# A change to a kernel

A Trainium2 kernel in Tile for eight cores. Each change is traced through the code before it is run; then its result is given, and at the end why.

## The inputs

From the reference program:

~~~python
kernel_name = 'mk_flamingo_gated_d1_seqx_r8_65349a'
~~~

The reference program's inputs, by name, type and shape, before any split over the cores:

~~~text
x: bfloat16 [32, 128, 128]
ctx_1024: bfloat16 [32, 128, 128]
mask_BxS2_ff0: bfloat16 [32, 128]
g_xattn: bfloat16 [1]
g_ffn: bfloat16 [1]
L0_xattn_wq: bfloat16 [128, 128]
L0_xattn_bq: bfloat16 [128]
L0_xattn_wk: bfloat16 [128, 128]
L0_xattn_bk: bfloat16 [128]
L0_xattn_wv: bfloat16 [128, 128]
L0_xattn_bv: bfloat16 [128]
L0_xattn_wo: bfloat16 [128, 128]
L0_xattn_bo: bfloat16 [128]
L0_ffn_gate_w: bfloat16 [128, 8]
L0_ffn_w1: bfloat16 [8, 128, 512]
L0_ffn_w3: bfloat16 [8, 128, 512]
L0_ffn_w2: bfloat16 [8, 512, 128]
~~~

## The kernel

This version passes the check below.

~~~python
import numpy as np
import ml_dtypes
import concourse.bass as bass
from concourse import mybir
from concourse.libnrt import PhysicalAddress, get_dma_mask_from_physical, logical_to_physical_core_id
AX = ("core_a", "core_b", "hbm")
BF = mybir.dt.bfloat16
F32 = mybir.dt.float32
U32 = mybir.dt.uint32
ALU = mybir.AluOpType
ACT = mybir.ActivationFunctionType
NB, S, D, H, DK, E, F = 4, 128, 128, 16, 8, 8, 512
NC = F // 128
def input_shard_spec():
    return {"x": (AX, None, None), "ctx_1024": (AX, None, None), "mask_BxS2_ff0": (AX, None)}
def send_mask(src, dst):
    full = get_dma_mask_from_physical(src, dst)
    engines = [i for i in range(16) if full >> i & 1]
    if len(engines) > 8:
        engines = engines[::2]
    return sum(1 << i for i in engines)
def constants():
    i = np.arange(128)
    window = (np.abs(i[:, None] - i[None, :]) <= 32) | (i[:, None] < 16) | (i[None, :] < 16)
    keep = window.astype(np.float32)
    cb = np.concatenate([np.eye(128), keep], 1).astype(ml_dtypes.bfloat16)
    hm = ((i[:, None] // 8) % 4 == np.arange(4)[None, :]).astype(np.float32)
    io = np.tile(np.arange(8, dtype=np.float32), (128, 1))
    cf = np.concatenate([np.eye(128, dtype=np.float32), hm, io], 1).astype(np.float32)
    return cb, cf
def kernel(tc, ins, outs):
    nc = tc.nc
    out = outs[0]
    ov = out.rearrange("(r b) t d -> b t r d", b=NB)
    cb_np, cf_np = constants()
    cb_d, cf_d = nc.inline_tensor(cb_np, name="const_bf"), nc.inline_tensor(cf_np, name="const_f32")
    V, A, P, T, SP = nc.vector, nc.scalar, nc.gpsimd, nc.tensor, nc.sync
    with (
        tc.sbuf_pool(name="const", bufs=1) as cst,
        tc.sbuf_pool(name="work", bufs=3) as wk,
        tc.psum_pool(name="big", bufs=5) as pbig,
        tc.psum_pool(name="misc", bufs=3) as pmisc,
    ):
        def sb(shape, dt, name):
            return cst.tile(shape, dt, name=name)
        X = [sb([128, 2, D], BF, f"X{h}") for h in range(2)]
        C = sb([128, NB, D], BF, "C")
        CB, CF = sb([128, 256], BF, "CB"), sb([128, 140], F32, "CF")
        WQ, WK, WV, WO = (sb([128, 128], BF, n) for n in ("WQ", "WK", "WV", "WO"))
        GW, MK = sb([128, 8], BF, "GW"), sb([128, NB], BF, "MK")
        BQ, BK, BV = (sb([128, 1], BF, n) for n in ("BQ", "BK", "BV"))
        BO, GG = sb([1, 128], BF, "BO"), sb([128, 2], BF, "GG")
        W1, W3 = sb([128, E, F], BF, "W1"), sb([128, E, F], BF, "W3")
        W2 = sb([128, E, NC, D], BF, "W2")
        xv = ins["x"].rearrange("b t d -> t b d")
        SP.dma_start(out=X[0][:], in_=xv[:, 0:2])
        A.dma_start(out=C[:], in_=ins["ctx_1024"].rearrange("b t d -> t b d"))
        SP.dma_start(out=CB[:], in_=cb_d[:])
        A.dma_start(out=WK[:], in_=ins["L0_xattn_wk"][:])
        P.dma_start(out=BK[:], in_=ins["L0_xattn_bk"][:].unsqueeze(1))
        SP.dma_start(out=X[1][:], in_=xv[:, 2:4])
        A.dma_start(out=WV[:], in_=ins["L0_xattn_wv"][:])
        SP.dma_start(out=WQ[:], in_=ins["L0_xattn_wq"][:])
        P.dma_start(out=MK[:], in_=ins["mask_BxS2_ff0"].rearrange("b s -> s b"))
        SP.dma_start(out=BQ[:], in_=ins["L0_xattn_bq"][:].unsqueeze(1))
        SP.dma_start(out=CF[:], in_=cf_d[:])
        P.dma_start(out=GG[:, 0:1], in_=ins["g_xattn"][:].unsqueeze(0).broadcast_to([128, 1]))
        P.dma_start(out=GG[:, 1:2], in_=ins["g_ffn"][:].unsqueeze(0).broadcast_to([128, 1]))
        SP.dma_start(out=WO[:], in_=ins["L0_xattn_wo"][:])
        SP.dma_start(out=BV[:], in_=ins["L0_xattn_bv"][:].unsqueeze(1))
        SP.dma_start(out=BO[:], in_=ins["L0_xattn_bo"][:].unsqueeze(0))
        SP.dma_start(out=GW[:], in_=ins["L0_ffn_gate_w"][:])
        for lo, hi in ((0, 2), (2, 8)):
            SP.dma_start(out=W1[:, lo:hi], in_=ins["L0_ffn_w1"][lo:hi].rearrange("e d f -> d e f"))
            SP.dma_start(out=W3[:, lo:hi], in_=ins["L0_ffn_w3"][lo:hi].rearrange("e d f -> d e f"))
            SP.dma_start(out=W2[:, lo:hi], in_=ins["L0_ffn_w2"][lo:hi].rearrange("e (p c) d -> p e c d", c=NC))
        IDB, WM = CB[:, 0:128], CB[:, 128:256]
        IDF, HM, IOT = CF[:, 0:128], CF[:, 128:132], CF[:, 132:140]
        HALF, ONES, warm = sb([128, 2], F32, "HALF"), sb([1, 128], BF, "ONES"), sb([128, 2], F32, "warm")
        V.memset(HALF[:], -0.5)
        V.memset(ONES[:], 1.0)
        A.activation(warm[:], HALF[:], ACT.Exp)
        CT, XT = sb([128, NB, 128], BF, "CT"), sb([128, NB, 128], BF, "XT")
        KT, QT = sb([128, NB, 128], BF, "KT"), sb([128, NB, 128], BF, "QT")
        QX, VX = sb([128, NB, 4, 128], BF, "QX"), sb([128, NB, H, DK + 1], BF, "VX")
        XN = sb([128, NB, D], BF, "XN")
        st, mv, rs = sb([128, NB, 6], F32, "st"), sb([128, NB, 2], F32, "mv"), sb([128, NB], F32, "rs")
        TG, EM, TGH = sb([128, 2], F32, "TG"), sb([128, NB], F32, "EM"), sb([128, 1], F32, "TGH")
        def rstd(dst, var):
            P.tensor_scalar(dst, var, 1e-5, None, ALU.add)
            P.tensor_tensor(dst, dst, HALF[:, 0:dst.shape[1]], ALU.pow)
        for h in range(2):
            for b in (2 * h, 2 * h + 1):
                V.bn_stats(st[:, b], X[h][:, b - 2 * h])
                V.bn_aggr(mv[:, b], st[:, b])
            rstd(rs[:, 2 * h:2 * h + 2], mv[:, 2 * h:2 * h + 2, 1])
        ct_ps = pmisc.tile([128, NB, 128], BF, name="ct_ps", tag="m")
        for b in range(NB):
            T.transpose(ct_ps[:, b], C[:, b], IDB)
        A.copy(CT[:], ct_ps[:])
        k_ps = pbig.tile([128, NB, 128], F32, name="k_ps", tag="b")
        T.matmul(k_ps[:], WK[:], CT[:], start=True, stop=True)
        A.activation(KT[:], k_ps[:], ACT.Identity, bias=BK[:])
        for h in range(2):
            hb = slice(2 * h, 2 * h + 2)
            xt_ps = pmisc.tile([128, 2, 128], BF, name="xt_ps", tag="m")
            for b in (2 * h, 2 * h + 1):
                V.tensor_scalar(XN[:, b], X[h][:, b - 2 * h], mv[:, b, 0:1], rs[:, b:b + 1], ALU.subtract, ALU.mult)
                T.transpose(xt_ps[:, b - 2 * h], XN[:, b], IDB)
            V.tensor_copy(XT[:, hb], xt_ps[:])
            q_ps = pbig.tile([128, 2, 128], F32, name="q_ps", tag="b")
            T.matmul(q_ps[:], WQ[:], XT[:, hb], start=True, stop=True)
            A.activation(QT[:, hb], q_ps[:], ACT.Identity, bias=BQ[:])
            for v in range(4):
                V.tensor_scalar(QX[:, hb, v], QT[:, hb], HM[:, v:v + 1], None, ALU.mult)
        A.activation(EM[:], MK[:], ACT.Exp)
        v_ps = pbig.tile([128, NB, 128], F32, name="v_ps", tag="b")
        for b in range(NB):
            T.matmul(v_ps[:, b], CT[:, b], WV[:], start=True, stop=True)
        for b in range(NB):
            V.tensor_scalar(VX[:, b, :, 0:DK], v_ps[:, b].rearrange("p (h k) -> p h k", h=H), EM[:, b:b + 1], None, ALU.mult)
        P.tensor_copy(VX[:, :, :, DK], EM[:].unsqueeze(2).broadcast_to([128, NB, H]))
        X1, BVB = sb([128, NB, D], F32, "XRES"), sb([128, 128], BF, "BVB")
        BR, WOF, GWF = sb([128, 128], F32, "BR"), sb([128, 128], F32, "WOF"), sb([128, 8], F32, "GWF")
        def residual():
            A.activation(TG[:], GG[:], ACT.Tanh)
            P.tensor_scalar(TGH[:], TG[:, 1:2], 0.5, None, ALU.mult)
            P.tensor_copy(BVB[:], BV[:].broadcast_to([128, 128]))
            P.tensor_copy(WOF[:], WO[:])
            P.tensor_copy(GWF[:], GW[:])
            b_ps = pmisc.tile([128, 128], F32, name="b_ps", tag="m")
            T.matmul(b_ps[:], BVB[:], WO[:], start=True, stop=False)
            T.matmul(b_ps[:], ONES[:], BO[:], start=False, stop=True)
            V.tensor_scalar(BR[:], b_ps[:], TG[:, 0:1], None, ALU.mult)
            for h in range(2):
                P.tensor_tensor(X1[:, 2 * h:2 * h + 2], X[h][:], BR[:].unsqueeze(1).broadcast_to([128, 2, 128]), ALU.add)
        RD = sb([128, NB, H], F32, "RD")
        ACC, ACC2 = sb([128, NB, D], F32, "ACC"), sb([128, NB, D], F32, "ACC2")
        NT, GWT = sb([128, NB, 128], BF, "NT"), sb([128, NB, E], F32, "GWT")
        PT = {}
        last_exp = None
        def scores(b):
            nonlocal last_exp
            PT[b] = wk.tile([128, 4, 4, 128], BF, name="PT")
            for g in range(4):
                s_ps = pbig.tile([128, 4, 128], F32, name="s_ps", tag="b")
                rows = slice(32 * g, 32 * g + 32)
                T.matmul(s_ps[:], KT[rows, b], QX[rows, b], start=True, stop=True)
                last_exp = A.activation(PT[b][:, g], s_ps[:], ACT.Exp, scale=float(1.0 / np.sqrt(DK)))
                V.tensor_tensor(PT[b][:, g], PT[b][:, g], WM.unsqueeze(1).broadcast_to([128, 4, 128]), ALU.mult)
        def attend(b):
            fp = pmisc.tile([128, 512], F32, name="fp", tag="m")
            o_ps = fp[:, 0:144].rearrange("p (h k) -> p h k", h=H)
            ot_ps, w_ps, n_ps, l_ps = fp[:, 144:272], fp[:, 272:400], fp[:, 0:128], fp[:, 400:408]
            for h in range(H):
                T.matmul(o_ps[:, h], PT[b][:, h // 4, h % 4], VX[:, b, h], start=True, stop=True)
            V.reciprocal(RD[:, b], o_ps[:, :, DK])
            O = wk.tile([128, H, DK], F32, name="O")
            V.tensor_tensor(O[:], o_ps[:, :, 0:DK], RD[:, b].unsqueeze(2).broadcast_to([128, H, DK]), ALU.mult)
            T.transpose(ot_ps, O[:].rearrange("p h k -> p (h k)"), IDF)
            OT = wk.tile([128, 128], F32, name="OT")
            V.tensor_copy(OT[:], ot_ps)
            T.matmul(w_ps, OT[:], WOF[:], start=True, stop=True)
            V.scalar_tensor_tensor(ACC[:, b], w_ps, TG[:, 0:1], X1[:, b], ALU.mult, ALU.add)
            st2, mv2, rs2 = (wk.tile([128, n], F32, name=f"ln{n}") for n in (6, 2, 1))
            V.bn_stats(st2[:], ACC[:, b])
            V.bn_aggr(mv2[:], st2[:])
            rstd(rs2[:], mv2[:, 1:2])
            N2 = wk.tile([128, 128], F32, name="N2")
            V.tensor_scalar(N2[:], ACC[:, b], mv2[:, 0:1], rs2[:], ALU.subtract, ALU.mult)
            T.transpose(n_ps, N2[:], IDF)
            V.tensor_copy(NT[:, b], n_ps)
            NTF = wk.tile([128, 128], F32, name="NTF")
            V.tensor_copy(NTF[:], n_ps)
            T.matmul(l_ps, NTF[:], GWF[:], start=True, stop=True)
            lg, top = wk.tile([128, 8], F32, name="lg"), wk.tile([128, 8], F32, name="top")
            idx, idf = wk.tile([128, 8], U32, name="idx"), wk.tile([128, 2], F32, name="idf")
            V.tensor_copy(lg[:], l_ps)
            V.max(top[:], lg[:])
            V.max_index(idx[:], top[:], lg[:])
            P.tensor_copy(idf[:], idx[:, 0:2])
            dl, th, ww = (wk.tile([128, n], F32, name=nm) for n, nm in ((1, "dl"), (1, "th"), (2, "ww")))
            P.tensor_tensor(dl[:], top[:, 0:1], top[:, 1:2], ALU.subtract)
            A.activation(th[:], dl[:], ACT.Tanh, scale=0.5)
            P.tensor_scalar(ww[:, 0:1], th[:], 1.0, TGH[:], ALU.add, ALU.mult)
            P.tensor_tensor(ww[:, 1:2], TG[:, 1:2], ww[:, 0:1], ALU.subtract)
            g0, g1 = wk.tile([128, 8], F32, name="g0"), wk.tile([128, 8], F32, name="g1")
            P.tensor_scalar(g0[:], IOT, idf[:, 0:1], ww[:, 0:1], ALU.is_equal, ALU.mult)
            P.tensor_scalar(g1[:], IOT, idf[:, 1:2], ww[:, 1:2], ALU.is_equal, ALU.mult)
            P.tensor_tensor(GWT[:, b], g0[:], g1[:], ALU.add)
        scores(0)
        residual()
        scores(1)
        attend(0)
        scores(2)
        attend(1)
        scores(3)
        attend(2)
        attend(3)
        G = [sb([128, 8, D], BF, f"G{b}") for b in range(NB)]
        for b in range(NB):
            P.memset(G[b][:], 0.0)
        R = cst.tile([128, NB, D], BF, name="R")
        with tc.collective(replica_groups=[list(range(8))], shared_outs=[g[:] for g in G], sems=NB) as cc:
            for b in range(NB):
                for e in range(E):
                    h1 = pbig.tile([128, NC, 128], F32, name="h1", tag="b")
                    h3 = pbig.tile([128, NC, 128], F32, name="h3", tag="b")
                    w1v = W1[:, e].rearrange("d (p c) -> d c p", c=NC)
                    w3v = W3[:, e].rearrange("d (p c) -> d c p", c=NC)
                    for c in range(NC):
                        T.matmul(h1[:, c], w1v[:, c], NT[:, b], start=True, stop=True)
                    for c in range(NC):
                        T.matmul(h3[:, c], w3v[:, c], NT[:, b], start=True, stop=True)
                    sl = wk.tile([128, NC, 128], BF, name="sl")
                    with tc.issue_after(last_exp.ins):
                        A.activation(sl[:], h1[:], ACT.Silu)
                    hh = wk.tile([128, NC, 128], BF, name="hh")
                    V.tensor_tensor(hh[:], h3[:], sl[:], ALU.mult)
                    y = pmisc.tile([128, 128], F32, name="y", tag="m")
                    for c in range(NC):
                        T.matmul(y[:], hh[:, c], W2[:, e, c], start=(c == 0), stop=(c == NC - 1))
                    if e % 2 == 0:
                        V.scalar_tensor_tensor(ACC[:, b], y[:], GWT[:, b, e:e + 1], ACC[:, b], ALU.mult, ALU.add)
                    else:
                        ya = wk.tile([128, 128], F32, name="ya")
                        dst = ACC2[:, b] if e == 1 else ya[:]
                        A.activation(dst, y[:], ACT.Copy, scale=GWT[:, b, e:e + 1])
                        if e > 1:
                            P.tensor_tensor(ACC2[:, b], ACC2[:, b], ya[:], ALU.add)
                V.tensor_tensor(R[:, b], ACC[:, b], ACC2[:, b], ALU.add)
                for arm in tc.SwitchCoreId([mybir.EngineType.Pool]):
                    rank = arm.logical % 8
                    if rank == 0:
                        cc.wait_entry_barrier(synchronizes=[G[b][:]])
                        P.tensor_copy(G[b][:, 0, :], R[:, b])
                        cc.wait_inc(cc.sems[b], 7 * 8, acquire=[G[b][:]])
                    else:
                        root = logical_to_physical_core_id(arm.logical - rank, arm.node_id_4, trn_type="TRN2")
                        pa = PhysicalAddress.from_phys(root, node_id=arm.node_id_4)
                        cc.remote_dma(G[b][:, rank, :], R[:, b], remote_sem=cc.sems[b], pid=pa.pnc,
                                      routing_id=pa.rid, dma_engine_mask=send_mask(arm.pa.phys, root))
                SP.dma_start(out=ov[b], in_=G[b][:])
~~~

## The check

Each version is built for the chip and then run in the instruction-level simulator with its race detector on. The run must end, and the outputs must be finite and agree with the reference within bounds. A version can fail by a data race, a semaphore race, a deadlock, NaN or inf, wrong values, a read of memory that it has not written, or a refusal by the build. The simulator fills memory that was never written with NaN and refuses most reads of bytes that still belong to an earlier tile. Tile gives a tile its slot at its first write; tiles of one tag take their slots in the order in which the code first writes them, while other ready work may be reordered; a deadlock over slots is found when the kernel is built.

## Change 1, to the kernel above

~~~diff
--- before.py
+++ after.py
@@ -22,12 +22,40 @@
 def constants():
     i = np.arange(128)
     window = (np.abs(i[:, None] - i[None, :]) <= 32) | (i[:, None] < 16) | (i[None, :] < 16)
-    keep = window.astype(np.float32)
-    cb = np.concatenate([np.eye(128), keep], 1).astype(ml_dtypes.bfloat16)
+    neg = np.where(window, 0.0, -1e30)
+    cb = np.concatenate([np.eye(128), neg], 1).astype(ml_dtypes.bfloat16)
     hm = ((i[:, None] // 8) % 4 == np.arange(4)[None, :]).astype(np.float32)
     io = np.tile(np.arange(8, dtype=np.float32), (128, 1))
     cf = np.concatenate([np.eye(128, dtype=np.float32), hm, io], 1).astype(np.float32)
     return cb, cf
+class Plan:
+    def __init__(self, slots, hop=0.18):
+        self.ops, self.slots, self.hop = [], slots, hop
+    def op(self, key, eng, us, deps, fn, acq=(), rel=()):
+        self.ops.append((key, eng, us, tuple(deps), fn, tuple(acq), tuple(rel)))
+    def run(self, start):
+        end, free, left = dict(start), {}, list(self.ops)
+        pools = {t: [0.0] * n for t, n in self.slots.items()}
+        while left:
+            best = None
+            for i, (key, eng, us, deps, fn, acq, rel) in enumerate(left):
+                if any(d not in end for d in deps):
+                    continue
+                if any(len(pools[t]) < acq.count(t) for t in acq):
+                    continue
+                t0 = max([free.get(eng, 0.0)] + [end[d] + self.hop for d in deps]
+                         + [sorted(pools[t])[acq.count(t) - 1] + self.hop for t in acq])
+                if best is None or t0 < best[0] - 1e-9:
+                    best = (t0, i)
+            t0, i = best
+            key, eng, us, deps, fn, acq, rel = left.pop(i)
+            for t in acq:
+                pools[t].remove(min(pools[t]))
+            end[key] = free[eng] = t0 + us
+            for t in rel:
+                pools[t].append(end[key])
+            fn()
+        return end
 def kernel(tc, ins, outs):
     nc = tc.nc
     out = outs[0]
@@ -74,8 +102,9 @@
             SP.dma_start(out=W1[:, lo:hi], in_=ins["L0_ffn_w1"][lo:hi].rearrange("e d f -> d e f"))
             SP.dma_start(out=W3[:, lo:hi], in_=ins["L0_ffn_w3"][lo:hi].rearrange("e d f -> d e f"))
             SP.dma_start(out=W2[:, lo:hi], in_=ins["L0_ffn_w2"][lo:hi].rearrange("e (p c) d -> p e c d", c=NC))
-        IDB, WM = CB[:, 0:128], CB[:, 128:256]
+        IDB, NEG = CB[:, 0:128], CB[:, 128:256]
         IDF, HM, IOT = CF[:, 0:128], CF[:, 128:132], CF[:, 132:140]
+        G = [sb([128, 8, D], BF, f"G{b}") for b in range(NB)]
         HALF, ONES, warm = sb([128, 2], F32, "HALF"), sb([1, 128], BF, "ONES"), sb([128, 2], F32, "warm")
         V.memset(HALF[:], -0.5)
         V.memset(ONES[:], 1.0)
@@ -86,158 +115,206 @@
         XN = sb([128, NB, D], BF, "XN")
         st, mv, rs = sb([128, NB, 6], F32, "st"), sb([128, NB, 2], F32, "mv"), sb([128, NB], F32, "rs")
         TG, EM, TGH = sb([128, 2], F32, "TG"), sb([128, NB], F32, "EM"), sb([128, 1], F32, "TGH")
+        X1, BVB = sb([128, NB, D], F32, "XRES"), sb([128, 128], BF, "BVB")
+        BR, WOF, GWF = sb([128, 128], F32, "BR"), sb([128, 128], F32, "WOF"), sb([128, 8], F32, "GWF")
+        RD = sb([128, NB, H], F32, "RD")
+        ACC, ACC2 = sb([128, NB, D], F32, "ACC"), sb([128, NB, D], F32, "ACC2")
+        NT, GWT = sb([128, NB, 128], BF, "NT"), sb([128, NB, E], F32, "GWT")
+        PT = [sb([128, 4, 4, 128], BF, f"PT{b}") for b in range(NB)]
+        R = sb([128, NB, D], BF, "R")
+        SCALE = float(1.0 / np.sqrt(DK))
+        t = {}
+        plan = Plan({"b": 5, "m": 3})
+        op = plan.op
         def rstd(dst, var):
             P.tensor_scalar(dst, var, 1e-5, None, ALU.add)
             P.tensor_tensor(dst, dst, HALF[:, 0:dst.shape[1]], ALU.pow)
-        for h in range(2):
+        def psum(key, pool, tag, shape, dt=F32):
+            t[key] = pool.tile(shape, dt, name=key.rstrip("0123456789_"), tag=tag)
+            return t[key]
+        def bn(h):
             for b in (2 * h, 2 * h + 1):
                 V.bn_stats(st[:, b], X[h][:, b - 2 * h])
+            for b in (2 * h, 2 * h + 1):
                 V.bn_aggr(mv[:, b], st[:, b])
-            rstd(rs[:, 2 * h:2 * h + 2], mv[:, 2 * h:2 * h + 2, 1])
-        ct_ps = pmisc.tile([128, NB, 128], BF, name="ct_ps", tag="m")
-        for b in range(NB):
-            T.transpose(ct_ps[:, b], C[:, b], IDB)
-        A.copy(CT[:], ct_ps[:])
-        k_ps = pbig.tile([128, NB, 128], F32, name="k_ps", tag="b")
-        T.matmul(k_ps[:], WK[:], CT[:], start=True, stop=True)
-        A.activation(KT[:], k_ps[:], ACT.Identity, bias=BK[:])
+        def xn(h):
+            for b in (2 * h, 2 * h + 1):
+                V.tensor_scalar(XN[:, b], X[h][:, b - 2 * h], mv[:, b, 0:1], rs[:, b:b + 1], ALU.subtract, ALU.mult)
+        def xt(h):
+            p = psum(f"xt{h}", pmisc, "m", [128, 2, 128], BF)
+            for b in (2 * h, 2 * h + 1):
+                T.transpose(p[:, b - 2 * h], XN[:, b], IDB)
+        def qx(h):
+            hb = slice(2 * h, 2 * h + 2)
+            for v in range(4):
+                V.tensor_scalar(QX[:, hb, v], QT[:, hb], HM[:, v:v + 1], None, ALU.mult)
+        def ct():
+            p = psum("ct", pmisc, "m", [128, NB, 128], BF)
+            for b in range(NB):
+                T.transpose(p[:, b], C[:, b], IDB)
+        def vmm():
+            p = psum("v", pbig, "b", [128, NB, 128])
+            for b in range(NB):
+                T.matmul(p[:, b], CT[:, b], WV[:], start=True, stop=True)
+        def vx():
+            for b in range(NB):
+                V.tensor_scalar(VX[:, b, :, 0:DK], t["v"][:, b].rearrange("p (h k) -> p h k", h=H), EM[:, b:b + 1], None, ALU.mult)
+        def brow():
+            p = psum("br", pmisc, "m", [128, 128])
+            T.matmul(p[:], BVB[:], WO[:], start=True, stop=False)
+            T.matmul(p[:], ONES[:], BO[:], start=False, stop=True)
+        op("bn0", "V", 0.6, ["x0"], lambda: bn(0))
+        op("rs0", "P", 0.6, ["bn0"], lambda: rstd(rs[:, 0:2], mv[:, 0:2, 1]))
+        op("ct", "T", 0.5, ["c"], ct, ["m"])
+        op("CT", "A", 0.5, ["ct"], lambda: A.copy(CT[:], t["ct"][:]), (), ["m"])
+        op("k", "T", 0.45, ["CT"], lambda: T.matmul(psum("k", pbig, "b", [128, NB, 128])[:], WK[:], CT[:], start=True, stop=True), ["b"])
+        op("KT", "A", 0.55, ["k"], lambda: A.activation(KT[:], t["k"][:], ACT.Identity, bias=BK[:]), (), ["b"])
+        op("bn1", "V", 0.6, ["x1"], lambda: bn(1))
+        op("xn0", "V", 0.45, ["rs0"], lambda: xn(0))
+        op("rs1", "P", 0.6, ["bn1"], lambda: rstd(rs[:, 2:4], mv[:, 2:4, 1]))
+        op("EM", "A", 0.1, ["KT"], lambda: A.activation(EM[:], MK[:], ACT.Exp))
+        op("TG", "A", 0.1, ["EM"], lambda: A.activation(TG[:], GG[:], ACT.Tanh))
         for h in range(2):
             hb = slice(2 * h, 2 * h + 2)
-            xt_ps = pmisc.tile([128, 2, 128], BF, name="xt_ps", tag="m")
-            for b in (2 * h, 2 * h + 1):
-                V.tensor_scalar(XN[:, b], X[h][:, b - 2 * h], mv[:, b, 0:1], rs[:, b:b + 1], ALU.subtract, ALU.mult)
-                T.transpose(xt_ps[:, b - 2 * h], XN[:, b], IDB)
-            V.tensor_copy(XT[:, hb], xt_ps[:])
-            q_ps = pbig.tile([128, 2, 128], F32, name="q_ps", tag="b")
-            T.matmul(q_ps[:], WQ[:], XT[:, hb], start=True, stop=True)
-            A.activation(QT[:, hb], q_ps[:], ACT.Identity, bias=BQ[:])
-            for v in range(4):
-                V.tensor_scalar(QX[:, hb, v], QT[:, hb], HM[:, v:v + 1], None, ALU.mult)
-        A.activation(EM[:], MK[:], ACT.Exp)
-        v_ps = pbig.tile([128, NB, 128], F32, name="v_ps", tag="b")
-        for b in range(NB):
-            T.matmul(v_ps[:, b], CT[:, b], WV[:], start=True, stop=True)
-        for b in range(NB):
-            V.tensor_scalar(VX[:, b, :, 0:DK], v_ps[:, b].rearrange("p (h k) -> p h k", h=H), EM[:, b:b + 1], None, ALU.mult)
-        P.tensor_copy(VX[:, :, :, DK], EM[:].unsqueeze(2).broadcast_to([128, NB, H]))
-        X1, BVB = sb([128, NB, D], F32, "XRES"), sb([128, 128], BF, "BVB")
-        BR, WOF, GWF = sb([128, 128], F32, "BR"), sb([128, 128], F32, "WOF"), sb([128, 8], F32, "GWF")
-        def residual():
-            A.activation(TG[:], GG[:], ACT.Tanh)
-            P.tensor_scalar(TGH[:], TG[:, 1:2], 0.5, None, ALU.mult)
-            P.tensor_copy(BVB[:], BV[:].broadcast_to([128, 128]))
-            P.tensor_copy(WOF[:], WO[:])
-            P.tensor_copy(GWF[:], GW[:])
-            b_ps = pmisc.tile([128, 128], F32, name="b_ps", tag="m")
-            T.matmul(b_ps[:], BVB[:], WO[:], start=True, stop=False)
-            T.matmul(b_ps[:], ONES[:], BO[:], start=False, stop=True)
-            V.tensor_scalar(BR[:], b_ps[:], TG[:, 0:1], None, ALU.mult)
-            for h in range(2):
-                P.tensor_tensor(X1[:, 2 * h:2 * h + 2], X[h][:], BR[:].unsqueeze(1).broadcast_to([128, 2, 128]), ALU.add)
-        RD = sb([128, NB, H], F32, "RD")
-        ACC, ACC2 = sb([128, NB, D], F32, "ACC"), sb([128, NB, D], F32, "ACC2")
-        NT, GWT = sb([128, NB, 128], BF, "NT"), sb([128, NB, E], F32, "GWT")
-        PT = {}
-        last_exp = None
+            if h == 1:
+                op("xn1", "V", 0.45, ["rs1"], lambda: xn(1))
+            op(f"xt{h}", "T", 0.25, [f"xn{h}"], lambda h=h: xt(h), ["m"])
+            op(f"XT{h}", "V", 0.2, [f"xt{h}"], lambda h=h, hb=hb: V.tensor_copy(XT[:, hb], t[f"xt{h}"][:]), (), ["m"])
+            op(f"q{h}", "T", 0.3, [f"XT{h}"], lambda h=h, hb=hb: T.matmul(psum(f"q{h}", pbig, "b", [128, 2, 128])[:], WQ[:], XT[:, hb], start=True, stop=True), ["b"])
+            op(f"QT{h}", "A", 0.36, [f"q{h}", "KT"], lambda h=h, hb=hb: A.activation(QT[:, hb], t[f"q{h}"][:], ACT.Identity, bias=BQ[:]), (), ["b"])
+            op(f"qx{h}", "V", 0.8, [f"QT{h}"], lambda h=h: qx(h))
+        def smask(b, g):
+            T.matmul(psum(f"s{b}_{g}", pbig, "b", [128, 4, 128])[:], IDB, NEG.unsqueeze(1).broadcast_to([128, 4, 128]), start=True, stop=False)
         def scores(b):
-            nonlocal last_exp
-            PT[b] = wk.tile([128, 4, 4, 128], BF, name="PT")
             for g in range(4):
-                s_ps = pbig.tile([128, 4, 128], F32, name="s_ps", tag="b")
                 rows = slice(32 * g, 32 * g + 32)
-                T.matmul(s_ps[:], KT[rows, b], QX[rows, b], start=True, stop=True)
-                last_exp = A.activation(PT[b][:, g], s_ps[:], ACT.Exp, scale=float(1.0 / np.sqrt(DK)))
-                V.tensor_tensor(PT[b][:, g], PT[b][:, g], WM.unsqueeze(1).broadcast_to([128, 4, 128]), ALU.mult)
-        def attend(b):
-            fp = pmisc.tile([128, 512], F32, name="fp", tag="m")
-            o_ps = fp[:, 0:144].rearrange("p (h k) -> p h k", h=H)
-            ot_ps, w_ps, n_ps, l_ps = fp[:, 144:272], fp[:, 272:400], fp[:, 0:128], fp[:, 400:408]
-            for h in range(H):
-                T.matmul(o_ps[:, h], PT[b][:, h // 4, h % 4], VX[:, b, h], start=True, stop=True)
-            V.reciprocal(RD[:, b], o_ps[:, :, DK])
-            O = wk.tile([128, H, DK], F32, name="O")
-            V.tensor_tensor(O[:], o_ps[:, :, 0:DK], RD[:, b].unsqueeze(2).broadcast_to([128, H, DK]), ALU.mult)
-            T.transpose(ot_ps, O[:].rearrange("p h k -> p (h k)"), IDF)
-            OT = wk.tile([128, 128], F32, name="OT")
-            V.tensor_copy(OT[:], ot_ps)
-            T.matmul(w_ps, OT[:], WOF[:], start=True, stop=True)
-            V.scalar_tensor_tensor(ACC[:, b], w_ps, TG[:, 0:1], X1[:, b], ALU.mult, ALU.add)
-            st2, mv2, rs2 = (wk.tile([128, n], F32, name=f"ln{n}") for n in (6, 2, 1))
-            V.bn_stats(st2[:], ACC[:, b])
-            V.bn_aggr(mv2[:], st2[:])
-            rstd(rs2[:], mv2[:, 1:2])
-            N2 = wk.tile([128, 128], F32, name="N2")
-            V.tensor_scalar(N2[:], ACC[:, b], mv2[:, 0:1], rs2[:], ALU.subtract, ALU.mult)
-            T.transpose(n_ps, N2[:], IDF)
-            V.tensor_copy(NT[:, b], n_ps)
-            NTF = wk.tile([128, 128], F32, name="NTF")
-            V.tensor_copy(NTF[:], n_ps)
-            T.matmul(l_ps, NTF[:], GWF[:], start=True, stop=True)
-            lg, top = wk.tile([128, 8], F32, name="lg"), wk.tile([128, 8], F32, name="top")
-            idx, idf = wk.tile([128, 8], U32, name="idx"), wk.tile([128, 2], F32, name="idf")
-            V.tensor_copy(lg[:], l_ps)
-            V.max(top[:], lg[:])
-            V.max_index(idx[:], top[:], lg[:])
-            P.tensor_copy(idf[:], idx[:, 0:2])
-            dl, th, ww = (wk.tile([128, n], F32, name=nm) for n, nm in ((1, "dl"), (1, "th"), (2, "ww")))
-            P.tensor_tensor(dl[:], top[:, 0:1], top[:, 1:2], ALU.subtract)
-            A.activation(th[:], dl[:], ACT.Tanh, scale=0.5)
-            P.tensor_scalar(ww[:, 0:1], th[:], 1.0, TGH[:], ALU.add, ALU.mult)
-            P.tensor_tensor(ww[:, 1:2], TG[:, 1:2], ww[:, 0:1], ALU.subtract)
-            g0, g1 = wk.tile([128, 8], F32, name="g0"), wk.tile([128, 8], F32, name="g1")
-            P.tensor_scalar(g0[:], IOT, idf[:, 0:1], ww[:, 0:1], ALU.is_equal, ALU.mult)
-            P.tensor_scalar(g1[:], IOT, idf[:, 1:2], ww[:, 1:2], ALU.is_equal, ALU.mult)
-            P.tensor_tensor(GWT[:, b], g0[:], g1[:], ALU.add)
-        scores(0)
-        residual()
-        scores(1)
-        attend(0)
-        scores(2)
-        attend(1)
-        scores(3)
-        attend(2)
-        attend(3)
-        G = [sb([128, 8, D], BF, f"G{b}") for b in range(NB)]
-        for b in range(NB):
-            P.memset(G[b][:], 0.0)
-        R = cst.tile([128, NB, D], BF, name="R")
+                T.matmul(t[f"s{b}_{g}"][:], KT[rows, b], QX[rows, b], start=False, stop=True)
+        def attn_ops(b):
+            for g in range(4):
+                op(f"mask{b}{g}", "T", 0.3, ["KT"], lambda g=g: smask(b, g), ["b"])
+            op(f"sc{b}", "T", 0.5, [f"mask{b}{g}" for g in range(4)] + [f"qx{b // 2}", "KT"], lambda: scores(b))
+            for g in range(4):
+                op(f"exp{b}{g}", "A", 0.48, [f"sc{b}", "TG"], lambda g=g: A.activation(PT[b][:, g], t[f"s{b}_{g}"][:], ACT.Exp, scale=SCALE), (), ["b"])
+        def attend_ops(b):
+            w = {}
+            def pv():
+                fp = psum(f"fp{b}", pmisc, "m", [128, 512])
+                w["o"] = fp[:, 0:144].rearrange("p (h k) -> p h k", h=H)
+                w["ot"], w["w"], w["n"], w["l"] = fp[:, 144:272], fp[:, 272:400], fp[:, 0:128], fp[:, 400:408]
+                for h in range(H):
+                    T.matmul(w["o"][:, h], PT[b][:, h // 4, h % 4], VX[:, b, h], start=True, stop=True)
+            def tile(n, shape, dt=F32):
+                w[n] = wk.tile(shape, dt, name=n)
+                return w[n][:]
+            k = f"exp{b}3"
+            def seq(name, eng, us, fn, extra=(), acq=(), rel=()):
+                nonlocal k
+                op(f"{name}{b}", eng, us, [k, *extra], fn, acq, rel)
+                k = f"{name}{b}"
+            seq("pv", "T", 0.6, pv, ["VX"], ["m"])
+            seq("rd", "V", 0.17, lambda: V.reciprocal(RD[:, b], w["o"][:, :, DK]))
+            seq("O", "V", 0.2, lambda: V.tensor_tensor(tile("O", [128, H, DK]), w["o"][:, :, 0:DK], RD[:, b].unsqueeze(2).broadcast_to([128, H, DK]), ALU.mult))
+            seq("ot", "T", 0.2, lambda: T.transpose(w["ot"], w["O"][:].rearrange("p h k -> p (h k)"), IDF))
+            seq("OT", "V", 0.2, lambda: V.tensor_copy(tile("OT", [128, 128]), w["ot"]))
+            seq("wo", "T", 0.4, lambda: T.matmul(w["w"], w["OT"][:], WOF[:], start=True, stop=True), ["WOF"])
+            seq("x2", "V", 0.27, lambda: V.scalar_tensor_tensor(ACC[:, b], w["w"], TG[:, 0:1], X1[:, b], ALU.mult, ALU.add), ["X1"])
+            seq("st", "V", 0.2, lambda: V.bn_stats(tile("st2", [128, 6]), ACC[:, b]))
+            seq("mv", "V", 0.08, lambda: V.bn_aggr(tile("mv2", [128, 2]), w["st2"][:]))
+            seq("r2", "P", 0.8, lambda: rstd(tile("rs2", [128, 1]), w["mv2"][:, 1:2]))
+            seq("N2", "V", 0.26, lambda: V.tensor_scalar(tile("N2", [128, 128]), ACC[:, b], w["mv2"][:, 0:1], w["rs2"][:], ALU.subtract, ALU.mult))
+            seq("n", "T", 0.2, lambda: T.transpose(w["n"], w["N2"][:], IDF))
+            seq("NT", "V", 0.2, lambda: V.tensor_copy(NT[:, b], w["n"]))
+            seq("NTF", "V", 0.2, lambda: V.tensor_copy(tile("NTF", [128, 128]), w["n"]))
+            seq("l", "T", 0.15, lambda: T.matmul(w["l"], w["NTF"][:], GWF[:], start=True, stop=True), ["WOF"])
+            seq("lg", "V", 0.08, lambda: V.tensor_copy(tile("lg", [128, 8]), w["l"]), (), (), ["m"])
+            seq("top", "V", 0.08, lambda: V.max(tile("top", [128, 8]), w["lg"][:]))
+            op(f"dl{b}", "P", 0.15, [k], lambda: P.tensor_tensor(tile("dl", [128, 1]), w["top"][:, 0:1], w["top"][:, 1:2], ALU.subtract))
+            seq("idx", "V", 0.08, lambda: V.max_index(tile("idx", [128, 8], U32), w["top"][:], w["lg"][:]))
+            seq("idf", "P", 0.13, lambda: P.tensor_copy(tile("idf", [128, 2]), w["idx"][:, 0:2]))
+            op(f"th{b}", "A", 0.1, [f"dl{b}"], lambda: A.activation(tile("th", [128, 1]), w["dl"][:], ACT.Tanh, scale=0.5))
+            def weights():
+                ww = tile("ww", [128, 2])
+                P.tensor_scalar(ww[:, 0:1], w["th"][:], 1.0, TGH[:], ALU.add, ALU.mult)
+                P.tensor_tensor(ww[:, 1:2], TG[:, 1:2], ww[:, 0:1], ALU.subtract)
+                P.tensor_scalar(tile("g0", [128, 8]), IOT, w["idf"][:, 0:1], ww[:, 0:1], ALU.is_equal, ALU.mult)
+                P.tensor_scalar(tile("g1", [128, 8]), IOT, w["idf"][:, 1:2], ww[:, 1:2], ALU.is_equal, ALU.mult)
+                P.tensor_tensor(GWT[:, b], w["g0"][:], w["g1"][:], ALU.add)
+            seq("gw", "P", 1.3, weights, [f"th{b}", "TGH"])
+        attn_ops(0)
+        op("v", "T", 0.4, ["CT"], vmm, ["b"])
+        op("VX", "V", 1.0, ["v", "EM"], vx, (), ["b"])
+        op("VX1", "P", 0.3, ["EM"], lambda: P.tensor_copy(VX[:, :, :, DK], EM[:].unsqueeze(2).broadcast_to([128, NB, H])))
+        attn_ops(1)
+        op("BVB", "P", 0.23, ["wo"], lambda: P.tensor_copy(BVB[:], BV[:].broadcast_to([128, 128])))
+        op("WOF", "P", 0.4, ["wo"], lambda: (P.tensor_copy(WOF[:], WO[:]), P.tensor_copy(GWF[:], GW[:])))
+        op("TGH", "P", 0.2, ["TG"], lambda: P.tensor_scalar(TGH[:], TG[:, 1:2], 0.5, None, ALU.mult))
+        op("br", "T", 0.3, ["BVB"], brow, ["m"])
+        op("BR", "V", 0.26, ["br", "TG"], lambda: V.tensor_scalar(BR[:], t["br"][:], TG[:, 0:1], None, ALU.mult), (), ["m"])
+        op("X1", "P", 1.3, ["BR"], lambda: [P.tensor_tensor(X1[:, 2 * h:2 * h + 2], X[h][:], BR[:].unsqueeze(1).broadcast_to([128, 2, 128]), ALU.add) for h in range(2)])
+        attend_ops(0)
+        attn_ops(2)
+        attend_ops(1)
+        attn_ops(3)
+        attend_ops(2)
+        attend_ops(3)
+        def expert_ops(b, e):
+            w = {}
+            w1v = W1[:, e].rearrange("d (p c) -> d c p", c=NC)
+            w3v = W3[:, e].rearrange("d (p c) -> d c p", c=NC)
+            def hmm(name, wv):
+                w[name] = pbig.tile([128, NC, 128], F32, name=name, tag="b")
+                for c in range(NC):
+                    T.matmul(w[name][:, c], wv[:, c], NT[:, b], start=True, stop=True)
+            def silu():
+                w["sl"] = wk.tile([128, NC, 128], BF, name="sl")
+                A.activation(w["sl"][:], w["h1"][:], ACT.Silu)
+            def hh():
+                w["hh"] = wk.tile([128, NC, 128], BF, name="hh")
+                V.tensor_tensor(w["hh"][:], w["h3"][:], w["sl"][:], ALU.mult)
+            def ymm():
+                w["y"] = pmisc.tile([128, 128], F32, name="y", tag="m")
+                for c in range(NC):
+                    T.matmul(w["y"][:], w["hh"][:, c], W2[:, e, c], start=(c == 0), stop=(c == NC - 1))
+            n = f"{b}{e}"
+            op(f"h1{n}", "T", 0.27, [f"NT{b}"], lambda: hmm("h1", w1v), ["b"])
+            op(f"h3{n}", "T", 0.27, [f"h1{n}"], lambda: hmm("h3", w3v), ["b"])
+            op(f"sl{n}", "A", 0.48, [f"h1{n}", "exp33"] + ([] if n == "00" else ["sl00"]), silu, (), ["b"])
+            op(f"hh{n}", "V", 0.6, [f"h3{n}", f"sl{n}"], hh, (), ["b"])
+            op(f"y{n}", "T", 0.27, [f"hh{n}"], ymm, ["m"])
+            gw = GWT[:, b, e:e + 1]
+            if e in (0, 2, 4):
+                op(f"z{n}", "V", 0.26, [f"y{n}", f"gw{b}"], lambda: V.scalar_tensor_tensor(ACC[:, b], w["y"][:], gw, ACC[:, b], ALU.mult, ALU.add), (), ["m"])
+            elif e == 7:
+                op(f"z{n}", "V", 0.26, [f"y{n}", f"S{b}"], lambda: V.scalar_tensor_tensor(R[:, b], w["y"][:], gw, ACC[:, b], ALU.mult, ALU.add), (), ["m"])
+            else:
+                def scaled():
+                    w["ya"] = wk.tile([128, 128], F32, name="ya") if e > 1 else None
+                    A.activation(w["ya"][:] if e > 1 else ACC2[:, b], w["y"][:], ACT.Copy, scale=gw)
+                op(f"z{n}", "A", 0.25, [f"y{n}", f"gw{b}"], scaled, (), ["m"])
+                if e > 1:
+                    op(f"a{n}", "P", 0.41, [f"z{n}"], lambda: P.tensor_tensor(ACC2[:, b], ACC2[:, b], w["ya"][:], ALU.add))
+            if e == 6:
+                op(f"S{b}", "P", 0.41, [f"a{n}", f"z{b}4"], lambda: P.tensor_tensor(ACC[:, b], ACC[:, b], ACC2[:, b], ALU.add))
         with tc.collective(replica_groups=[list(range(8))], shared_outs=[g[:] for g in G], sems=NB) as cc:
-            for b in range(NB):
-                for e in range(E):
-                    h1 = pbig.tile([128, NC, 128], F32, name="h1", tag="b")
-                    h3 = pbig.tile([128, NC, 128], F32, name="h3", tag="b")
-                    w1v = W1[:, e].rearrange("d (p c) -> d c p", c=NC)
-                    w3v = W3[:, e].rearrange("d (p c) -> d c p", c=NC)
-                    for c in range(NC):
-                        T.matmul(h1[:, c], w1v[:, c], NT[:, b], start=True, stop=True)
-                    for c in range(NC):
-                        T.matmul(h3[:, c], w3v[:, c], NT[:, b], start=True, stop=True)
-                    sl = wk.tile([128, NC, 128], BF, name="sl")
-                    with tc.issue_after(last_exp.ins):
-                        A.activation(sl[:], h1[:], ACT.Silu)
-                    hh = wk.tile([128, NC, 128], BF, name="hh")
-                    V.tensor_tensor(hh[:], h3[:], sl[:], ALU.mult)
-                    y = pmisc.tile([128, 128], F32, name="y", tag="m")
-                    for c in range(NC):
-                        T.matmul(y[:], hh[:, c], W2[:, e, c], start=(c == 0), stop=(c == NC - 1))
-                    if e % 2 == 0:
-                        V.scalar_tensor_tensor(ACC[:, b], y[:], GWT[:, b, e:e + 1], ACC[:, b], ALU.mult, ALU.add)
-                    else:
-                        ya = wk.tile([128, 128], F32, name="ya")
-                        dst = ACC2[:, b] if e == 1 else ya[:]
-                        A.activation(dst, y[:], ACT.Copy, scale=GWT[:, b, e:e + 1])
-                        if e > 1:
-                            P.tensor_tensor(ACC2[:, b], ACC2[:, b], ya[:], ALU.add)
-                V.tensor_tensor(R[:, b], ACC[:, b], ACC2[:, b], ALU.add)
+            def send(b):
                 for arm in tc.SwitchCoreId([mybir.EngineType.Pool]):
                     rank = arm.logical % 8
                     if rank == 0:
                         cc.wait_entry_barrier(synchronizes=[G[b][:]])
-                        P.tensor_copy(G[b][:, 0, :], R[:, b])
                         cc.wait_inc(cc.sems[b], 7 * 8, acquire=[G[b][:]])
                     else:
                         root = logical_to_physical_core_id(arm.logical - rank, arm.node_id_4, trn_type="TRN2")
                         pa = PhysicalAddress.from_phys(root, node_id=arm.node_id_4)
                         cc.remote_dma(G[b][:, rank, :], R[:, b], remote_sem=cc.sems[b], pid=pa.pnc,
                                       routing_id=pa.rid, dma_engine_mask=send_mask(arm.pa.phys, root))
-                SP.dma_start(out=ov[b], in_=G[b][:])
+                SP.dma_start(out=ov[b][:, 0], in_=R[:, b])
+                SP.dma_start(out=ov[b][:, 1:8], in_=G[b][:, 1:8])
+            for b in range(NB):
+                for e in range(E):
+                    expert_ops(b, e)
+                op(f"send{b}", "P", 1.0, [f"z{b}7"], lambda b=b: send(b))
+            for b in range(NB):
+                op(f"G{b}", "P", 0.9, ["gw2"], lambda b=b: P.memset(G[b][:], 0.0))
+            eng = mybir.EngineType
+            with tc.manual_schedule(engines={eng.PE, eng.Activation, eng.DVE, eng.Pool}):
+                plan.run({"x0": 2.5, "c": 3.0, "x1": 4.2, "wo": 6.5})
~~~

### Trace

1. The diff, hunk by hunk.
 - `constants`: the 0/1 keep mask becomes an additive one, 0 or -1e30, in the same `CB` columns 128:256.
 - `Plan`: a list scheduler that models engines and the PSUM tags `b` (5) and `m` (3), and calls `fn()` in planned order.
 - `WM` becomes `NEG`; `PT[b]` becomes a const tile, and `G` and `R`, const tiles already, move up.
 - Scores: per group a mask matmul (`start=True, stop=False`), then a K=32 matmul with `start=False`.
 - Attend and expert code are cut into ops; tags `O`, `sl`, `hh`, `ya` and others stay in `wk` with `bufs=3`.
 - Expert sums: e = 0, 2, 4 on Vector into `ACC`; 1, 3, 5, 6 on Scalar into `ACC2`; 7 fused with `S{b}` into `R`.
 - Output: row 0 goes from `R`, rows 1:8 from `G`; the memsets move behind `gw2`.
 - `tc.manual_schedule` fixes the order on PE, Activation, DVE and Pool.

2. Mask arithmetic. `IDB` transposed times `NEG` gives -1e30 or 0 on [key, (v, query)], and `window` is symmetric. Scaled by 0.354 it is about -3.5e29, and Exp gives 0. Every query keeps keys, so `reciprocal` gets a positive sum. Both matmuls are bf16 and fill one 512-column bank. The Trainium skill's PSUM page says `first_mm` clears the bank's bits and a later matmul without it adds where the bit is set. The score matmul writes the same 128 partitions and 512 columns, so it adds. No NaN here.

3. Row tiles. Does group g collide with its full-height mask in the same bank? Masks 0..3 precede scores 0..3. The TensorE page says matmuls start and complete in program order, and the measured collision concerns two row tiles of one tiling mode. A K=128 matmul occupies every row group, so no second tile runs beside it.

4. Dependency names. `exp33`, `gw2`, `S{b}`, `VX`, `X1`, `WOF` and `TGH` are all defined. `pv` names `VX` but not `VX1`, which writes column DK. In the plan EM ends at 6.00 and VX1 runs on Pool at about 6.18, while pv0 cannot start before exp03, near 11.1. The write is emitted first.

5. Can masks starve q0 or q1 of `b` slots and leave `best` None? KT ends at 5.72, so masks start at 5.90 or later. q0 starts at 5.80. At about 7.6 mask10 takes the fifth slot. exp00 ends at 9.32, so a slot is usable at 9.50. XT1 ends at 9.29, so q1 is ready at 9.47. Both want 9.50, and `t0 < best[0] - 1e-9` keeps the lower index, which is q1. The plan goes on. Masks also have lower indices than expert ops, so h1 does not starve mask30..33.

6. Expert sums. z{b}1 must precede a{b}3, and a{b}5 must precede S{b}. Experts of one b become ready in index order and ties go to the lower index, so their emission is FIFO. `ACC2` is written before it is added to, and `S{b}` sees all four Scalar terms.

7. Slots outside the plan. `Plan({"b": 5, "m": 3})` knows nothing of `wk`. The tile `hh` has three slots, so the fourth, hh03, needs y00 to have read the first. In the plan nothing ties hh03 to y00: hh ops need only h3 and sl, and they return `b` slots themselves. Can Vector receive hh03 before y00 can run?

8. Who holds `m` then? pv0 runs about 11.8, pv1 about 15.0 and pv2 about 17.5, each holding a bank until lg. The attend chain is some 4.2 us of work plus 0.18 per link, over 7 us. So fp0, fp1 and fp2 fill all three slots. lg0 ends near 19.8. exp33 ends near 19.6, so pv3 is ready for that bank at 19.99 and takes it. y00 must then wait for lg1.

9. Times of the two rivals. sl00 starts at 19.78 and hh00 near 20.4. sl01, sl02 and sl03 follow at 0.48 each, so all four are done near 22. Their h1/h3 inputs cost 0.54 per expert on TensorE, and `b` is free once the exps end. Meanwhile wo1 ends near 18.7, then x2, st, mv, and r2 to about 20.8. N2 follows near 21, the transpose, NT near 22.5, NTF, l, and lg1 about 24.

10. Vector order near lg1. When Vector is idle the earliest ready op starts. The chain of attend 1 leaves gaps before N2, between N2 and NT, between NT and NTF (the 0.18 hop) and between NTF and lg (about 0.5, for l). hh00, hh01, hh02 and hh03 can fill these four in turn. hh03 then stands in the Vector queue before lg1.

11. The cycle. hh03 on Vector waits for hh00's slot, which y00 must release. y00 waits for an `m` bank, which lg1 must release. lg1 stands behind hh03 on Vector, and `manual_schedule` fixes that order. These timings are hand estimates, so one hh more or less could fit. If hh03 comes after lg1, the same shape returns: fp2 and fp3 still hold two banks, y00's bank returns only at z00 on Vector, and y01 needs it while hh04 needs y01. hh ops arrive about every 0.6 us, and a y/z turn through one bank takes nearly 0.9.

12. Remaining places. In the old code those engines' order was free, so ready work could go around a blocked hh. `G[b]` memsets follow gw2 and must be emitted before `send{b}`; with z07 held back by the same `m` pressure they probably are. Output row 0 is read from `R`, which z{b}7 writes, and the rows 1:8 are covered by the memset and `acquire`.

13. Weighing. Masking, accumulation and names hold. The weak place is the planner's ignorance of the three `hh` slots, joined with a fixed Vector order while all `m` banks are with attend. A cycle over slots is the likeliest first failure, to be found at build time; a pass would need hh03 to stay behind lg1 and later pairs likewise.

Verdict before the run: it deadlocks (chance of passing: 36 in 100).

### Result

The version failed with a data race.

~~~text
concourse.bass_interp.WorkerRaceCondition: Worker process crashed during simulation: 1 (exit code 1)
Worker 1 raised bass_rust.RaceCondition: Multi-core race on G0_148: prior op issued by core 0, current op issued by core 3 (detected on core 0)
WRITE(G0_148) without proper synchronization with prior op WRITE(G0_148) which is core 0 Pool instruction #53, but this WRITE is only synchronized with core 0 Pool instructions through #4.
Prior Instruction I-778 :  PL Memset wait:S[DMAHOSTGEN0_88]>=16 out=[dt.bfloat16@G0_148_set:[[1024, 128], [1, 1024]]] mode=Const constant=0  update:S[Pool_88]++1 layer=timed_kernel
Current Instruction I-855 :  PL RemoteDMAHostgenTriggerAnt wait:S[monotonic_255]>=R[Pool_monotonic_255_cnt] out=[dt.bfloat16@G0_148_set+384:[[1024, 128], [1, 128]]] in=[dt.bfloat16@R_185_set:[[512, 128], [1, 128]]] local_sem_update=SyncUpdate(sync_type='semaphore', id=126, ant_name='DMAHOSTGEN1_88', update_mode='sem-add-imm', update_value=8, update_reg=None) dma_engine_masks=[21845] alu_ops=[0] n_srcs=[1] n_dsts=[1] dst_core_ids=[4] dst_routing_ids=[0] dst_write_sems=[101] dst_write_sem_names=['collective_0_88'] src_core_ids=[256] src_read_sems=[256] src_read_sem_names=['']  layer=timed_kernel
Prior Instruction Traceback:
File "kernel.py", line 320, in kernel
plan.run({"x0": 2.5, "c": 3.0, "x1": 4.2, "wo": 6.5})
File "kernel.py", line 57, in run
fn()
File "kernel.py", line 317, in <lambda>
op(f"G{b}", "P", 0.9, ["gw2"], lambda b=b: P.memset(G[b][:], 0.0))
Current Instruction Traceback:
File "kernel.py", line 320, in kernel
plan.run({"x0": 2.5, "c": 3.0, "x1": 4.2, "wo": 6.5})
File "kernel.py", line 57, in run
~~~

## Trying a fix

Core 3's remote write into row 3 of `G0` (offset 384 = 3 x 128) races with core 0's own `P.memset` of `G0`, Pool instruction #53. Core 3 is ordered only behind core 0's Pool instructions through #4, likely its entry signal. That signal covers only uses of `shared_outs` emitted before `tc.collective` opens. The line `op(f"G{b}", ...)` runs each memset from `plan.run`, inside the collective and after `gw2`, so peers may write first and be zeroed. Emission before `send{b}` orders only the local core. A repair can put all four memsets before the collective; `G1` to `G3` have the same slip. Dropping them would leave unwritten memory for the output DMA on nonzero ranks, and moving only their deps keeps them behind the signal.

~~~diff
--- before.py
+++ after.py
@@ -296,4 +296,6 @@
             if e == 6:
                 op(f"S{b}", "P", 0.41, [f"a{n}", f"z{b}4"], lambda: P.tensor_tensor(ACC[:, b], ACC[:, b], ACC2[:, b], ALU.add))
+        for b in range(NB):
+            P.memset(G[b][:], 0.0)
         with tc.collective(replica_groups=[list(range(8))], shared_outs=[g[:] for g in G], sems=NB) as cc:
             def send(b):
@@ -314,6 +316,4 @@
                     expert_ops(b, e)
                 op(f"send{b}", "P", 1.0, [f"z{b}7"], lambda b=b: send(b))
-            for b in range(NB):
-                op(f"G{b}", "P", 0.9, ["gw2"], lambda b=b: P.memset(G[b][:], 0.0))
             eng = mybir.EngineType
             with tc.manual_schedule(engines={eng.PE, eng.Activation, eng.DVE, eng.Pool}):
~~~

The entry signal now follows all four memsets, as in the passing kernel, so every peer's write is ordered after them. No planned op depends on `G{b}`, and the tiles keep their space. Removing four modelled Pool ops of 0.9 can shift the fixed order and reopen a cycle over the `wk` or PSUM slots. Wrong values behind the race are possible but less likely. Chance of passing: 86 in 100.

The patched version passed the check.

The run confirms that zeros written above `with tc.collective` end the race for all four `G` tiles; the patched version was not run on a chip. The try's reading of Pool #4 as the entry signal remains a guess, since that instruction is not printed. This cures the fault. It gives up the placement of the memsets behind `gw2` on Pool. By the same rule they could stand right after the allocation of `G`. The two hunks were tested only together.

## Why change 1 failed

The deciding rule is that entering the collective offers its `shared_outs` to the peers, and a peer's `remote_dma` is ordered only after that handshake. It comes from the race message together with the passing kernel, where the four memsets stood above `with tc.collective` and so came before the handshake. `wait_inc` adds no order here: it makes core 0's later accesses wait, and does not hold a peer.

On a chip each send waits for `z{b}7`, planned after the memset of `G[b]`, though that is a margin of time between cores (not run), not an order.

The trace in hindsight. Step 12 reached the right lines and closed them too early: "`G[b]` memsets follow gw2 and must be emitted before `send{b}`", and the rows "are covered by the memset and `acquire`". It checked order on one core and assumed that this and `acquire` also order the peers' writes. Step 1 noted the move behind `gw2` but not that it crosses `with tc.collective`.

Steps 7 to 11 and 13 forecast a slot cycle through `hh`. The kernel built and ran far enough to report a race, so no such cycle was found at build. The patched version keeps the same `hh` tile, pools and set of planned Vector ops and passed, so it does not have that fault either. Step 10's order of hh03 before lg1, on which step 11 builds, rested on estimated times that were carried to a conclusion without a full run of `Plan`. Step 10 also gave the gaps in attend 1's chain to the hh ops alone and left out the Vector ops of attend 2 and 3, which compete for them and have lower indices.

To carry over. When a change moves a local access to bytes of a `shared_outs` buffer that peers write, such as its initialisation, and the access must come before their writes, check that it still stands before the `with tc.collective` line; order before the core's own send does not order it against a peer's remote write unless that peer waits for the send before it writes, and `acquire=` does not either.
